# A change to a kernel

A Trainium2 kernel in raw Bass. Each change is traced through the code before it is run; then its result is given, and at the end why.

## The inputs

From the reference program:

~~~python
kernel_name = 'mk_xattn_ffn_d1_seqx_r8_ae4e09'
~~~

The reference program's inputs, by name, type and shape:

~~~text
x: float32 [8, 128, 128]
ctx_1024: float32 [8, 128, 128]
L0_xattn_wq: float32 [128, 128]
L0_xattn_bq: float32 [128]
L0_xattn_wk: float32 [128, 128]
L0_xattn_bk: float32 [128]
L0_xattn_wv: float32 [128, 128]
L0_xattn_bv: float32 [128]
L0_xattn_wo: float32 [128, 128]
L0_xattn_bo: float32 [128]
L0_ffn_norm_scale: float32 [128]
L0_ffn_gate_w: float32 [32, 128]
L0_ffn_gate_b: float32 [32]
L0_ffn_w1: float32 [32, 256, 128]
L0_ffn_b1: float32 [32, 256]
L0_ffn_w2: float32 [32, 128, 128]
L0_ffn_b2: float32 [32, 128]
~~~

## The kernel

This version passes the check below. Parts that the changes do not touch are left out, as marked.

~~~python
from contextlib import ExitStack
import numpy as np
import concourse.bass as bass
from concourse import mybir
F32 = mybir.dt.float32
BF16 = mybir.dt.bfloat16
I32 = mybir.dt.int32
U32 = mybir.dt.uint32
ALU = mybir.AluOpType
ACT = mybir.ActivationFunctionType
AX = mybir.AxisListType
P = 128
B = 8
D = 128
H = 16
DK = D // H
G = 4
HP = H // 2
E = 32
K = 4
FF = 128
TOK = B * P
C = 64
UNITS = 64
TILES = 48
PAIRS = TILES // 2
FIRST = E
SINGLES = E // 2
DOUBLE = UNITS - TILES
WB = 8
PE_ROWS = (1, 3, 5, 7)
U = 4
ITEMS = [(0,), (1,)] + [(2 * q, 2 * q + 1) for q in range(1, PAIRS)]
START = 3
BEFORE = [sum(map(len, ITEMS[:i])) for i in range(len(ITEMS) + 1)]
PARTS = ((0, 1), (1, 4), (4, 8))
ROW = D + 4
LIMIT = 7.0
ROUND = 3.0 * 2.0 ** 22
ALPHA = 1.702
EPS = 1e-5
C_ID, C_TRI, C_IOTA, C_BASE, C_CODE, C_P, C_DUMMY = 0, 128, 256, 288, 320, 352, 353
C_PAIR = C_DUMMY + TILES
C_NEXT, C_HALF, C_PART, C_MASK = C_PAIR + 1, C_PAIR + 2, C_PAIR + 3, C_PAIR + 4
C_BQ, C_BK, C_BV, C_END = C_MASK + 4, C_MASK + 8, C_MASK + 9, C_MASK + 11
C_BQF = C_MASK + 10
GH = H // G
SLOTS = 3
SUMMED = B - 3
def sent_back(i):
    return 16 * sum(len(ITEMS[j]) for j in range(i % U, i + 1, U))
def fetched(q):
    return 32 * (q // U + 1) - (16 if q % U == 0 else 0)
def shape_constants(bq, bk, bv):
    c = np.zeros((P, C_END), np.float32)
# ... lines 56 to 58 left out
    c[:, C_IOTA:C_IOTA + E] = np.arange(E)
    c[:, C_BASE:C_BASE + E] = TOK * np.arange(E)
    b, k = np.meshgrid(np.arange(B), np.arange(K), indexing="ij")
    c[:, C_CODE:C_CODE + B * K] = (b * P * K + k).reshape(-1)[None, :] + K * p[:, None]
    c[:, C_P] = p
    c[:, C_DUMMY:C_DUMMY + TILES] = K * TOK + C * E + P * np.arange(TILES)[None, :] + p[:, None]
    c[:, C_NEXT] = p + 1
    c[:, C_HALF] = p % C
    c[:, C_PART] = np.where(p < 3 * E, p % E, -1)
    c[:, C_PAIR] = p % 32 // 2
    c[:, C_MASK:C_MASK + GH] = p[:, None] // DK % GH == np.arange(GH)[None, :]
    c[p, C_BQ + p // DK % GH] = bq
    c[:, C_BK] = bk
    c[:, C_BV] = bv
    c[:, C_BQF] = bq
    return c
def blank_rows():
    r = np.zeros((C, E, ROW), np.float32)
    r[:, :, D] = K * TOK + C * np.arange(E)[None, :] + np.arange(C)[:, None]
    return r
def build(nc, x, ctxT, wqkvT, woT, bo, scale, gateT, gate_b, w12T, b12, blank, consts, out):
    ctx = ExitStack()
    def sb(name, shape, dt=F32):
        return ctx.enter_context(nc.sbuf_tensor(name, shape, dt))
    def sem(name):
        return ctx.enter_context(nc.semaphore(name))
    with ctx:
        routed = nc.dram_tensor("routed", (E * TOK, ROW), F32, kind="Internal").ap()
        returned = nc.dram_tensor("returned", (K * TOK + C * E + TILES * P, D), F32, kind="Internal").ap()
        x_sb = sb("x_sb", [P, B, D])
        xbo = sb("xbo", [P, B, D])
        cT_all = sb("cT_all", [P, B, P])
        yT_all = sb("yT_all", [P, B, P])
        wqkv_sb = sb("wqkv_sb", [P, 3 * D])
        wo_sb = sb("wo_sb", [P, D])
        bo_sb = sb("bo_sb", [P, D])
        sc_sb = sb("sc_sb", [P, D])
        gate_sb = sb("gate_sb", [P, E])
        gb_sb = sb("gb_sb", [P, E])
        g_sb = sb("g_sb", [P, E])
        cst = sb("cst", [P, C_END])
        w12_sb = sb("w12_sb", [P, E, 2 * FF + D])
        wb = sb("wb", [P, WB, 2, 2 * FF + D])
        b_sb = sb("b_sb", [3 * E, 2 * FF + D])
        b_res = sb("b_res", [2 * E, 2, 2 * FF + D])
        bias_tab = sb("bias_tab", [P, 2 * FF + D], BF16)
        oh_first = sb("oh_first", [P, E], BF16)
        oh_unit = sb("oh_unit", [P, UNITS], BF16)
        tri_bf = sb("tri_bf", [P, P], BF16)
        sel = sb("sel", [P, GH, P], BF16)
        id_bf = sb("id_bf", [P, P], BF16)
        less_base = sb("less_base", [P, E], BF16)
        bo_full = sb("bo_full", [P, D])
        ones_bf = sb("ones_bf", [P, P], BF16)
        ones_f = sb("ones_f", [P, P])
        ident = cst[:, C_ID:C_ID + P]
        st1 = sb("st1", [P, B, 6])
        mv1 = sb("mv1", [P, B, 2])
        ve1 = sb("ve1", [P, B])
        rs1 = sb("rs1", [P, B])
        half_neg = sb("half_neg", [P, B])
        y_all = sb("y_all", [P, B, D])
        kT_sb = sb("kT_sb", [P, B, P])
        qm = sb("qm", [P, B, GH, P])
        diag_w = qm[:, 0:len(PE_ROWS), :, :]
        v_ext = sb("v_ext", [P, 2, H, 32])
        table_ahead = sb("table_ahead", [P, 1])
        mx = sb("mx", [P, G, 32], BF16)
        mx_words = mx[:, :, :].bitcast(F32)
        mx_parts = mx[:, :, :].rearrange("p g (c two) -> p g c two", two=2)
        mT_sb = sb("mT_sb", [P, P], BF16)
        pT = sb("pT", [P, 2, 2, HP // 2, P])
        oT = sb("oT", [P, G, P])
        rden = sb("rden", [P, H, 1])
        on = sb("on", [P, D])
        onT = sb("onT", [P, P])
        x2 = sb("x2", [P, B, D])
        st2 = sb("st2", [P, 6])
        mv2 = sb("mv2", [P, 2])
        ve2 = sb("ve2", [P, 1])
        rs2 = sb("rs2", [P, 1])
        xr = sb("xr", [P, B, D])
        st3 = sb("st3", [P, B, 6])
        mv3 = sb("mv3", [P, B, 2])
        ve3 = sb("ve3", [P, B])
        rs3 = sb("rs3", [P, B])
        a3 = sb("a3", [P, B])
        c3 = sb("c3", [P, B])
        tmp = sb("tmp", [P, D])
        rows = sb("rows", [P, SLOTS, K, ROW])
        tT = sb("tT", [P, P])
        top = sb("top", [P, B, 8])
        topi = sb("topi", [P, 8], U32)
        ew = sb("ew", [P, B, K])
        sw = sb("sw", [P, B])
        rsw = sb("rsw", [P, B])
        w_all = sb("w_all", [P, B, K])
        hot = sb("hot", [P, K, E])
        m_bf = sb("m_bf", [P, B - SUMMED, E], BF16)
        m_sum = sb("m_sum", [P, E], BF16)
        pl_hot = sb("pl_hot", [P, K, E])
        pos = sb("pos", [P, SLOTS, K], U32)
        cnt = sb("cnt", [UNITS, E])
        share = sb("share", [UNITS, E])
        whole = sb("whole", [UNITS, E])
        nt = sb("nt", [UNITS, E])
        ones_e = sb("ones_e", [UNITS, E])
        incl = sb("incl", [UNITS, E])
        excl = sb("excl", [UNITS, E])
        past = sb("past", [UNITS, E])
        plan = sb("plan", [UNITS, 4])
        ecol = sb("ecol", [UNITS, 1])
        e_hot = sb("e_hot", [UNITS, E])
        junk = sb("junk", [UNITS, 2, E])
        base_i = sb("base_i", [UNITS, 1])
        cnt_i = sb("cnt_i", [UNITS, 1])
        a_i = sb("a_i", [UNITS, 1])
        m_i = sb("m_i", [UNITS, 1])
        r0_i = sb("r0_i", [UNITS, 1])
        diag = sb("diag", [UNITS, 4, UNITS])
        tab = sb("tab", [1, 2, UNITS], I32)
        inv = sb("inv", [P, 3, TILES])
        aside = sb("aside", [P, TILES])
        xt = sb("xt", [P, TILES, ROW])
        xtT = sb("xtT", [P, 2, 2, P])
        glu = sb("glu", [P, 2, 2, FF])
        lin = sb("lin", [P, 2, 2, FF])
        sg = sb("sg", [P, 2, 2, FF])
        gs = sb("gs", [P, 2, 2, FF])
        hid = sb("hid", [P, 2, 2, FF])
        hidT = sb("hidT", [P, 2, 2, P])
        dest_all = sb("dest_all", [P, TILES], U32)
        fin = w12_sb[:, :, :].rearrange("p e c -> p (e c)")[:, 0:B * K * D].rearrange("p (b k d) -> p b k d", b=B, k=K)
        acc = y_all
        y_slots = [pT[:, i // 2, 1, 2 * (i % 2):2 * (i % 2) + 2, :] for i in range(U)]
        scores = [ctx.enter_context(nc.psum_tensor(f"scores{i}", [P, 1024], F32)) for i in range(2)]
        bank = [scores[0][:, 0:512], scores[0][:, 512:1024], scores[1][:, 0:512], scores[1][:, 512:1024]]
        bank += [ctx.enter_context(nc.psum_tensor(f"bank{i}", [P, 512], F32))[:, :] for i in range(4, 8)]
        mT_ps = [bank[4][:, 0:P], bank[6][:, 0:P]]
        v_ps = bank[7][:, 0:2 * D].rearrange("p (r d) -> p r d", r=2)
        onT_ps = bank[6][:, P:2 * P]
        wo_ps = bank[5][:, P:P + D]
        tT_ps = bank[5][:, 2 * P:3 * P]
        g_ps = bank[5][:, 3 * P:3 * P + E]
        rank_ps = bank[6][:, 2 * P:2 * P + E]
        bo_ps = bank[5][:, 0:P]
        tT_late = bank[1][:, 0:P]
        g_late = bank[0][:, 0:E]
        cst_ld = sem("cst_ld")
        qa_mm = sem("qa_mm")
        qb_mm = sem("qb_mm")
        kT_mm = sem("kT_mm")
        v_mm = sem("v_mm")
        qa_done = sem("qa_done")
        qb_done = sem("qb_done")
        kT_done = sem("kT_done")
        max_done = [sem("max_done0"), sem("max_done1")]
        split_done = [sem("split_done0"), sem("split_done1")]
        bo_mm = sem("bo_mm")
        bo_done = sem("bo_done")
        mT_mm = [sem("mT_mm0"), sem("mT_mm1")]
        mT_done = [sem("mT_done0"), sem("mT_done1")]
        rows_done = sem("rows_done")
        wqkv_ld = sem("wqkv_ld")
        ln_ld = sem("ln_ld")
        wo_ld = sem("wo_ld")
        ffw_ld = sem("ffw_ld")
        bias_ld = sem("bias_ld")
        filled = sem("filled")
        const_set = sem("const_set")
        pool_set = sem("pool_set")
        st1_done = sem("st1_done")
        mv1_done = sem("mv1_done")
        pool_turn = sem("pool_turn")
        dve_turn = sem("dve_turn")
        ve1_done = sem("ve1_done")
        rs1_done = sem("rs1_done")
        xbo_done = sem("xbo_done")
        bres_done = sem("bres_done")
        btab_set = sem("btab_set")
        btab_part = sem("btab_part")
        wb_ld = [sem(f"wb_ld{i}") for i in range(WB // 2)]
        y_done = sem("y_done")
        yT_mm = sem("yT_mm")
        yT_done = sem("yT_done")
        v_done = sem("v_done")
        x_ld = [sem(f"x_ld{i}") for i in range(3)]
        c_ld = [sem(f"c_ld{i}") for i in range(3)]
        s_mm = [sem("s_mm0"), sem("s_mm1")]
        st_mm = [sem("st_mm0"), sem("st_mm1")]
        exp_done = [sem("exp_done0"), sem("exp_done1")]
        pv_mm = sem("pv_mm")
        oT_done = sem("oT_done")
        o_mm = sem("o_mm")
        rden_done = sem("rden_done")
        on_done = sem("on_done")
        onT_mm = sem("onT_mm")
        onT_done = sem("onT_done")
        wo_mm = sem("wo_mm")
        x2_done = sem("x2_done")
        st2_done = sem("st2_done")
        mv2_done = sem("mv2_done")
        ve2_done = sem("ve2_done")
        rs2_done = sem("rs2_done")
        tmp_done = sem("tmp_done")
        code_set = sem("code_set")
        tT_mm = sem("tT_mm")
        tT_done = sem("tT_done")
        gate_mm = sem("gate_mm")
        g_done = sem("g_done")
        top_done = sem("top_done")
        topi_done = sem("topi_done")
        hot_done = sem("hot_done")
        m_done = sem("m_done")
        rank_mm = sem("rank_mm")
        msum_done = sem("msum_done")
        plhot_done = sem("plhot_done")
        pos_done = sem("pos_done")
        st3_done = sem("st3_done")
        mv3_done = sem("mv3_done")
        ve3_done = sem("ve3_done")
        rs3_done = sem("rs3_done")
        a3_done = sem("a3_done")
        xr_done = sem("xr_done")
        wsub_done = sem("wsub_done")
        ew_done = sem("ew_done")
        sw_done = sem("sw_done")
        rsw_done = sem("rsw_done")
        w_done = sem("w_done")
        sent = [sem(f"sent{i}") for i in range(SLOTS)]
        cnt_mm = sem("cnt_mm")
        plan_step = sem("plan_step")
        diag_done = sem("diag_done")
        plan_mm = sem("plan_mm")
        tab_done = sem("tab_done")
        inv_done = sem("inv_done")
        aside_done = sem("aside_done")
        first_ld = sem("first_ld")
        xa_ld = [sem(f"xa_ld{i}") for i in range(U)]
        xs_ld = [sem("xs_ld0"), sem("xs_ld1")]
        xb_ld = [sem("xb_ld0"), sem("xb_ld1")]
        xtT_mm = sem("xtT_mm")
        xtT_done = sem("xtT_done")
        h_mm = sem("h_mm")
        glu_done = sem("glu_done")
        lin_done = sem("lin_done")
        sg_done = sem("sg_done")
        gs_done = sem("gs_done")
        hid_done = sem("hid_done")
        hidT_mm = sem("hidT_mm")
        hidT_done = sem("hidT_done")
        y_mm = sem("y_mm")
        ysb_done = sem("ysb_done")
        code_done = sem("code_done")
        back = [sem(f"back{i}") for i in range(U)]
        fin_ld = [sem(f"fin_ld{b}") for b in range(B)]
        diag_w_done = sem("diag_w_done")
        weighed_mm = sem("weighed_mm")
        acc_done = [sem(f"acc_done{b}") for b in range(B)]
        out_st = sem("out_st")
        block = ctx.enter_context(nc.Block())
        def counts_of(e):
            return m_bf[:, max(e - SUMMED, 0), :]
        def table(engine, kind, row, start, count, top):
            _, vals = nc.values_load_multi_w_load_instructions(
                tab[0:1, row, bass.ds(start, count)], engines=(kind,), min_val=0, max_val=top,
                skip_runtime_bounds_check_because="the plan clamps the expert to E-1 and the row to the expert's")
            return list(vals)
        def load_starts(engine, j):
            starts = routed.rearrange("(e r) c -> r e c", e=E)[0:C]
            if j >= 2:
                engine.wait_ge(xs_ld[j % 2], 16 * (j // 2))
            engine.dma_start(xt[C:P, 4 * j:4 * j + 4, :], starts[:, 4 * j:4 * j + 4, :]).then_inc(xs_ld[j % 2], 16)
        def load_kept(engine, b):
            src = returned[0:K * TOK, :].rearrange("(b p k) d -> b p k d", k=K, p=P)
            engine.dma_start(fin[:, b, :, :], src[b]).then_inc(fin_ld[b], 16)
        def store_out(engine, b):
            engine.wait_ge(acc_done[b], K)
            engine.dma_start(out[b * P:(b + 1) * P, :], acc[:, b, :]).then_inc(out_st, 16)
        def weighted_sum(engine, bs):
            engine.wait_ge(w_done, 1)
            engine.wait_ge(xr_done, B)
            for k in range(K):
                for b in bs:
                    if k:
                        engine.wait_ge(acc_done[b], k)
                    else:
                        engine.wait_ge(fin_ld[b], 16)
                    engine.scalar_tensor_tensor(out=acc[:, b, :], in0=fin[:, b, k, :], scalar=w_all[:, b, k:k + 1],
                                                in1=acc[:, b, :] if k else xr[:, b, :],
                                                op0=ALU.mult, op1=ALU.add).then_inc(acc_done[b], 1)
        @block.sync
        def _(sp):
# ... lines 352 to 370 left out
            for q in range(PAIRS):
                d = q - SINGLES
                if d >= 0:
# ... lines 374 to 376 left out
                    row_q = row_d[0:2]
                else:
                    if q % 2 == 0 and q >= 4:
                        row_a = table(sp, mybir.EngineType.SP, 1, 2 * q, 4, E * TOK - C)
                    first = 2 * (q % 2) if q >= 4 else 2 * q
                    row_q = row_a[first:first + 2]
                if q >= U:
                    sp.wait_ge(xa_ld[q % U], fetched(q - U))
                for h in range(2):
                    landed = first_ld if q == 0 and h == 0 else xa_ld[q % U]
                    sp.dma_start(xt[0:C, 2 * q + h, :], routed[bass.ds(row_q[h], C), :]).then_inc(landed, 16)
                if q % 2 == 1 and 1 < q < SINGLES - 1:
# ... lines 389 to 402 left out
        def _(pool):
            pool.memset(half_neg[:, :], -0.5).then_inc(pool_set, 1)
            pool.memset(v_ext[:, :, :, :], 0.0).then_inc(pool_set, 1)
            pool.memset(mx[:, :, :], 0.0).then_inc(pool_set, 1)
            pool.memset(rows[:, :, :, D:ROW], 0.0).then_inc(pool_set, 1)
            pool.memset(bias_tab[:, :], 0.0).then_inc(btab_set, 1)
# ... lines 409 to 411 left out
            def root_one(i):
                lo, hi = PARTS[i]
                pool.wait_ge(ve1_done, i + 1)
                pool.tensor_tensor(rs1[:, lo:hi], ve1[:, lo:hi], half_neg[:, 0:hi - lo], ALU.pow).then_inc(rs1_done, 1)
            def add_bo(lo, hi):
                pool.wait_ge(bo_done, 1)
                for b in range(lo, hi):
                    pool.tensor_tensor(xbo[:, b, :], x_sb[:, b, :], bo_full[:, :], ALU.add).then_inc(xbo_done, 1)
# ... lines 420 to 436 left out
            def split_again():
                pool.wait_ge(s_mm[0], 4)
                pool.wait_ge(btab_part, 2)
                pool.wait_ge(bres_done, 1)
                pool.tensor_tensor(b_res[0:E, 1, :], b_res[0:E, 0, :], bias_tab[0:E, :], ALU.subtract).then_inc(bres_done, 1)
            def scatter(r, ks):
                pool.wait_ge(rows_done, r + 1)
                pool.wait_ge(pos_done, r + 1)
                pool.wait_ge(filled, 16)
                pool.sem_inc(pool_turn, 1)
                for k in ks:
                    pool.indirect_dma_start(
                        out=routed, out_offset=bass.IndirectOffsetOnAxis(ap=pos[:, r % SLOTS, k:k + 1], axis=0),
                        in_=rows[:, r % SLOTS, k, :], in_offset=None).then_inc(sent[r % SLOTS], 16)
            def root(c):
                if c >= 1:
                    pool.wait_ge(rows_done, c)
                    pool.wait_ge(g_done, c)
                if c < B - 2:
                    pool.wait_ge(mv2_done, c + 1)
                    pool.tensor_scalar(ve2[:, :], mv2[:, 1:2], 1.0 + EPS, EPS * EPS, ALU.mult,
                                       ALU.add).then_inc(ve2_done, 1)
                pool.wait_ge(ve2_done, c + 1)
                pool.tensor_tensor(rs2[:, :], ve2[:, :], half_neg[:, 0:1], ALU.pow).then_inc(rs2_done, 1)
            def write_codes(r):
                if r >= SLOTS:
                    pool.wait_ge(sent[r % SLOTS], 16 * K * (r // SLOTS))
                pool.sem_inc(pool_turn, 1)
                pool.tensor_copy(rows[:, r % SLOTS, :, D], cst[:, C_CODE + K * r:C_CODE + K * (r + 1)]).then_inc(code_set, 1)
            def add_counts(r):
                pool.wait_ge(rank_mm, r + 1)
                pool.tensor_tensor(m_sum[:, :], m_sum[:, :], counts_of(r), ALU.add).then_inc(msum_done, 1)
                pool.wait_ge(code_set, r + 1)
# ... lines 470 to 502 left out
        def _(act):
# ... lines 504 to 510 left out
            def copy(dst, src):
                return act.activation(dst, src, ACT.Copy)
            def by_row(src):
                return src.rearrange("p (b s) -> p b s", s=P)
            def take_y(i, src):
                lo, hi = PARTS[i]
                act.wait_ge(yT_mm, i + 1)
                copy(yT_all[:, lo:hi, :], by_row(src)).then_inc(yT_done, 1)
            def take_q(src):
                act.wait_ge(qa_mm, 1)
                for j in range(GH // 2):
                    act.activation(qm[:, 4:8, j, :], by_row(src), ACT.Identity, bias=cst[:, C_BQ + j:C_BQ + j + 1],
                                   scale=cst[:, C_MASK + j:C_MASK + j + 1]).then_inc(qa_done, 1)
            def take_k(i, src):
                lo, hi = PARTS[i]
                act.wait_ge(kT_mm, i + 1)
                act.activation(kT_sb[:, lo:hi, :], by_row(src), ACT.Identity,
                               bias=cst[:, C_BK:C_BK + 1]).then_inc(kT_done, 1)
            def take_v(r):
                act.wait_ge(v_mm, max(r + 1, 2))
                copy(v_ext[:, r % 2, :, 0:DK], v_ps[:, r % 2, :].rearrange("p (h d) -> p h d", h=H)).then_inc(v_done, 1)
            def round_bias(i):
                n = (3 - i) * E
                if i == 0:
                    act.wait_ge(bias_ld, 16)
                    act.wait_ge(btab_set, 1)
                else:
                    act.wait_ge(bres_done, i)
                src = b_res[0:n, i - 1, :] if i else b_sb[:, :]
                copy(bias_tab[0:n, :], src).then_inc(btab_part, 1)
            def exp_half(half, r):
                act.wait_ge(st_mm[half], r + 1)
                act.activation(pT[:, half, :, :, :], scores[half][:, :].rearrange("p (j i s) -> p j i s", j=2, i=HP // 2),
                               ACT.Exp, scale=float(DK) ** -0.5).then_inc(exp_done[half], 1)
            take_y(0, bank[0][:, 0:P])
            act.wait_ge(cst_ld, 16)
            take_k(0, bank[4][:, 0:P])
            def take_x2(c):
                act.wait_ge(tmp_done, c + 1)
                copy(x2[:, c, :], wo_ps).then_inc(x2_done, 1)
            def write_rows(c):
                if c >= SLOTS:
                    act.wait_ge(sent[c % SLOTS], 16 * K * (c // SLOTS))
                act.wait_ge(rs2_done, c + 1)
                act.activation(rows[:, c % SLOTS, :, 0:D], tmp[:, None, :].to_broadcast([P, K, D]), ACT.Copy,
                               scale=rs2[:, 0:1]).then_inc(rows_done, 1)
            def take_on(c):
                act.wait_ge(onT_mm, c + 1)
                copy(onT[:, :], onT_ps).then_inc(onT_done, 1)
            def take_o(b):
                act.wait_ge(pv_mm, b + 1)
                copy(oT[:, :, :], bank[7]).then_inc(oT_done, 1)
            def take_t(c, src):
                act.wait_ge(tT_mm, c + 1)
                copy(tT[:, :], src).then_inc(tT_done, 1)
            for s in range(B):
# ... lines 567 to 571 left out
                if b >= 0:
                    exp_half(1, b)
                act.wait_ge(mT_mm[0], a + 1)
                copy(mT_sb[0:64, :], mT_ps[0][0:64, :]).then_inc(mT_done[0], 1)
                if s == 0:
                    take_k(1, bank[6][:, P:4 * P])
# ... lines 578 to 588 left out
                if c >= 1:
                    take_t(c, tT_ps)
                act.wait_ge(mT_mm[1], a + 1)
                copy(mT_sb[64:128, :], mT_ps[1][64:128, :]).then_inc(mT_done[1], 1)
                if s == 0:
                    take_k(2, bank[7])
                    round_bias(0)
                if 1 <= a < B - 1:
                    take_v(a + 1)
                if s == 1:
                    take_q(bank[5])
                if c == 0:
                    take_x2(c)
                    take_t(c, tT_ps)
                    write_rows(c)
                if s in (2, 4):
                    round_bias(s // 2)
            take_on(B - 2)
            exp_half(1, B - 1)
            take_o(B - 1)
            take_t(B - 2, tT_late)
            take_x2(B - 2)
            write_rows(B - 2)
            take_on(B - 1)
            take_t(B - 1, tT_late)
            take_x2(B - 1)
            write_rows(B - 1)
            act.wait_ge(wsub_done, 1)
            act.activation(ew[:, :, :], ew[:, :, :], ACT.Exp).then_inc(ew_done, 1)
            act.activation(table_ahead[:, :], half_neg[:, 0:1], ACT.Sigmoid)
            for i in range(SLOTS):
                act.wait_ge(sent[i], 16 * K * len(range(i, B, SLOTS)))
            load_starts(act, 0)
            load_starts(act, 1)
            def take_rows(i):
                act.wait_ge(xtT_mm, i + 1)
                n = len(ITEMS[i])
                copy(xtT[:, i % 2, 0:n, :], bank[4 + i % 2][:, 0:n * P].rearrange("p (h s) -> p h s", h=n)).then_inc(xtT_done, 1)
            def pstep(i):
                par = i % 2
                if 1 <= i < START:
                    take_rows(i + 1)
                if i >= 1:
                    for h in range(len(ITEMS[i - 1])):
                        act.wait_ge(hidT_mm, BEFORE[i - 1] + h + 1)
                        copy(hidT[:, 1 - par, h, :], bank[6 + h][:, 0:P]).then_inc(hidT_done, 1)
                if START <= i < len(ITEMS) - 1:
                    take_rows(i + 1)
                if i < len(ITEMS):
                    n = len(ITEMS[i])
                    act.wait_ge(glu_done, i + 1)
                    act.activation(sg[:, par, 0:n, :], glu[:, par, 0:n, :], ACT.Sigmoid, scale=ALPHA).then_inc(sg_done, 1)
                if i >= 1:
                    n = len(ITEMS[i - 1])
                    act.wait_ge(y_mm, i)
                    if i - 1 >= U:
                        act.wait_ge(back[(i - 1) % U], sent_back(i - 1 - U))
                    copy(y_slots[(i - 1) % U][:, 0:n, :],
                         bank[3 - par][:, 0:n * D].rearrange("p (h d) -> p h d", h=n)).then_inc(ysb_done, 1)
            def fetch(u):
                if u % 4 == 0:
                    second.extend(table(act, mybir.EngineType.Activation, 0, TILES + u, 4, E - 1))
                act.dma_start(wb[:, u // 2, u % 2, :], w12T[:, bass.ds(second[u], 1), :]).then_inc(wb_ld[u // 4], 16)
            def spread_weights(j):
                if j == 0:
                    act.wait_ge(w_done, 1)
                for m in (2 * j, 2 * j + 1):
                    r, k = m // K, m % K
                    act.activation(diag_w[:, r, k, :], ident, ACT.Copy,
                                   scale=w_all[:, PE_ROWS[r], k:k + 1]).then_inc(diag_w_done, 1)
            second = []
            act.wait_ge(tab_done, 1)
            take_rows(0)
            take_rows(1)
            for i in range(len(ITEMS) + 1):
                pstep(i)
                if 4 <= i < 4 + 2 * WB:
                    fetch(i - 4)
                if SINGLES <= i < SINGLES + 8:
                    spread_weights(i - SINGLES)
            for i in range(len(ITEMS) - U, len(ITEMS)):
                act.wait_ge(back[i % U], sent_back(i))
            for b in PE_ROWS:
                load_kept(act, b)
            for i, b in enumerate(PE_ROWS):
                act.wait_ge(weighed_mm, i + 1)
                copy(acc[:, b, :], bank[i][:, 0:D]).then_inc(acc_done[b], K)
                store_out(act, b)
        @block.tensor
        def _(pe):
            def busy(k, b=7):
                for _ in range(k):
                    pe.matmul(bank[b], ones_bf[:, :], ones_bf[:, None, :].to_broadcast([P, 4, P]), start=True, stop=True)
            pe.wait_ge(const_set, 1)
            busy(9)
            def turn_y(i, dst):
                lo, hi = PARTS[i]
                pe.wait_ge(y_done, hi)
                for b in range(lo, hi):
                    ins = pe.transpose(dst[:, (b - lo) * P:(b - lo + 1) * P], y_all[:, b, :], ident)
                ins.then_inc(yT_mm, 1)
            def project_k(i, dst):
                lo, hi = PARTS[i]
                pe.wait_ge(c_ld[i], 16)
                pe.matmul(dst, wqkv_sb[:, D:2 * D], cT_all[:, lo:hi, :], start=True, stop=True).then_inc(kT_mm, 1)
            def project_q(i, dst):
                lo, hi = PARTS[i]
                pe.wait_ge(yT_done, i + 1)
                return pe.matmul(dst, wqkv_sb[:, 0:D], yT_all[:, lo:hi, :], start=True, stop=True)
            def project_v(r):
                pe.matmul(v_ps[:, r % 2, :], cT_all[:, r, :], wqkv_sb[:, 2 * D:3 * D], start=True, stop=True).then_inc(v_mm, 1)
            def group(g):
                return slice(32 * g, 32 * g + 32)
            def plain(g, r, j):
                return pe.matmul(bank[g][:, j * P:(j + 1) * P], qm[group(g), r, j, :], kT_sb[group(g), r, :],
                                 start=True, stop=True)
            def shift(g, j):
                pe.matmul(bank[g][:, j * P:(j + 1) * P], sel[group(g), j, :], mT_sb[group(g), :], start=True, stop=False)
            def shifted(g, r, j):
                return pe.matmul(bank[g][:, j * P:(j + 1) * P], kT_sb[group(g), r, :], qm[group(g), r, j, :],
                                 start=False, stop=True)
            def scores_block(half, row_plain, row_shifted):
                mine, other = (2 * half, 2 * half + 1), (2 - 2 * half, 3 - 2 * half)
                last = None
                for i in range(2 * GH):
                    if row_plain is not None and i < GH:
                        for g in mine:
                            last = plain(g, row_plain, i)
                        if i == GH - 1:
                            last.then_inc(s_mm[half], 1)
                    if row_shifted is not None:
                        for g in other:
                            if i % 2 == 0:
                                shift(g, i // 2)
                            else:
                                last = shifted(g, row_shifted, i // 2)
                        if i == 2 * GH - 1:
                            last.then_inc(st_mm[1 - half], 1)
            def weigh_values(half, par):
                for g in range(2):
                    for j in range(GH):
                        ins = pe.matmul(bank[7][32 * j:32 * j + 32, (2 * half + g) * P:(2 * half + g + 1) * P],
                                        v_ext[:, par, GH * (2 * half + g) + j, :], pT[:, half, g, j, :], start=True, stop=True)
                return ins
            def turn_max(half, r):
                pe.wait_ge(split_done[half], r + 1)
                pe.matmul(mT_ps[half][64 * half:64 * half + 64, :], mx[:, 2 * half:2 * half + 2, :], id_bf[:, :],
                          start=True, stop=True).then_inc(mT_mm[half], 1)
            def turn_on(c):
                pe.wait_ge(on_done, c + 1)
                pe.transpose(onT_ps, on[:, :], ident).then_inc(onT_mm, 1)
            def project_o(c):
                pe.wait_ge(xbo_done, c + 1)
                pe.matmul(wo_ps, ident, xbo[:, c, :], start=True, stop=False)
                pe.wait_ge(onT_done, c + 1)
                pe.matmul(wo_ps, onT[:, :], wo_sb[:, :], start=False, stop=True).then_inc(wo_mm, 1)
            def rank(e):
                pe.wait_ge(m_done, e + 1)
                pe.wait_ge(msum_done, min(e, SUMMED) + 2)
                pe.matmul(rank_ps, tri_bf[:, :], counts_of(e), start=True, stop=False)
                for late in range(SUMMED, e):
                    pe.matmul(rank_ps, ones_bf[:, :], counts_of(late), start=False, stop=False)
                pe.matmul(rank_ps, ones_bf[:, :], m_sum[:, :], start=False, stop=True).then_inc(rank_mm, 1)
            def turn_o(b):
                pe.wait_ge(oT_done, b + 1)
                for g in range(G):
                    ins = pe.transpose(bank[4][:, g * P:(g + 1) * P], oT[:, g, :], ident)
                ins.then_inc(o_mm, 1)
            def turn_t(c, dst):
                pe.wait_ge(tmp_done, c + 1)
                pe.transpose(dst, tmp[:, :], ident).then_inc(tT_mm, 1)
            def gate(c, dst):
                pe.wait_ge(tT_done, c + 1)
                pe.matmul(dst, tT[:, :], gate_sb[:, :], start=True, stop=True).then_inc(gate_mm, 1)
            pe.wait_ge(wqkv_ld, 16)
            project_k(0, bank[4][:, 0:P])
            pe.wait_ge(cst_ld, 16)
            turn_y(0, bank[0])
            busy(1)
            project_q(0, bank[2][:, 0:P]).then_inc(qb_mm, 1)
            busy(2)
            for s in range(B):
                a, b, c, e = s, s - 1, s - 2, s - 3
                if s == 0:
                    pe.wait_ge(kT_done, 1)
                    pe.wait_ge(qb_done, 1)
                if s == 1:
                    pe.wait_ge(kT_done, 2)
                    pe.wait_ge(qb_done, 4)
                if s == 4:
                    pe.wait_ge(qa_done, 2)
                    pe.wait_ge(qb_done, 8)
                if b >= 0:
                    pe.wait_ge(exp_done[0], b + 1)
                    pe.wait_ge(mT_done[1], b + 1)
                scores_block(0, a, b if b >= 0 else None)
                if s == 0:
                    scores_block(1, 0, None)
                    turn_y(1, bank[5])
                    project_k(1, bank[6][:, P:4 * P])
                    project_v(0)
                    project_v(1)
                    pe.wait_ge(const_set, 4)
                    turn_max(0, 0)
                    project_q(1, bank[5][:, 0:3 * P]).then_inc(qb_mm, 1)
                if s == 1:
                    pe.wait_ge(const_set, 5)
                    pe.wait_ge(wo_ld, 32)
                    pe.matmul(bo_ps, cst[:, C_BV:C_BV + 1].to_broadcast([P, P]), wo_sb[:, :],
                              start=True, stop=True).then_inc(bo_mm, 1)
                    pe.wait_ge(kT_done, 3)
                if c >= 0:
                    turn_on(c)
                if b >= 0:
                    if b >= 1:
                        pe.wait_ge(oT_done, b)
                    pe.wait_ge(v_done, b + 2 if b + 2 < B else B)
                    weigh_values(0, b % 2)
                if c >= 0:
                    if c >= 1:
                        pe.wait_ge(g_done, c)
                        project_o(c)
                if s >= 1:
                    turn_max(0, a)
                if b >= 0:
                    pe.wait_ge(exp_done[1], b + 1)
                    weigh_values(1, b % 2).then_inc(pv_mm, 1)
                if e >= 0:
                    rank(e)
                pe.wait_ge(mT_done[0], a + 1)
                scores_block(1, a if s else None, a)
                if s == 0:
                    pe.wait_ge(kT_done, 2)
                    turn_max(1, 0)
                    pe.wait_ge(v_done, 2)
                    project_k(2, bank[7])
                else:
                    if s == 1:
                        pe.wait_ge(bo_done, 1)
                        turn_y(2, bank[5])
                    if c == 0:
                        pe.wait_ge(qa_done, 2)
                        pe.wait_ge(qb_done, 8)
                        project_o(0)
                    turn_o(b)
                    if a < B - 1:
                        project_v(a + 1)
                    if c >= 1:
                        pe.wait_ge(x2_done, c + 1)
                        turn_t(c, tT_ps)
                    if e >= 0:
                        pe.wait_ge(plhot_done, e + 1)
                    turn_max(1, a)
                    if s == 1:
                        project_q(2, bank[5]).then_inc(qa_mm, 1)
                    if c == 0:
                        pe.wait_ge(x2_done, 1)
                        turn_t(c, tT_ps)
                    if c >= 0:
                        gate(c, g_ps)
            pe.wait_ge(exp_done[0], B)
            pe.wait_ge(mT_done[1], B)
            turn_on(B - 2)
            scores_block(0, None, B - 1)
            pe.wait_ge(onT_done, B - 1)
            rank(B - 3)
            pe.wait_ge(g_done, B - 2)
            project_o(B - 2)
            pe.wait_ge(oT_done, B - 1)
            weigh_values(0, (B - 1) % 2)
            pe.wait_ge(exp_done[1], B)
            weigh_values(1, (B - 1) % 2).then_inc(pv_mm, 1)
            turn_t(B - 2, tT_late)
            busy(1, 3)
            turn_o(B - 1)
            gate(B - 2, g_late)
            busy(2, 3)
            pe.wait_ge(plhot_done, B - 2)
            turn_on(B - 1)
            pe.wait_ge(x2_done, B - 1)
            busy(2, 3)
            project_o(B - 1)
            rank(B - 2)
            busy(3, 3)
            turn_t(B - 1, tT_late)
            busy(2, 3)
            pe.wait_ge(g_done, B - 1)
            gate(B - 1, g_late)
            busy(5, 3)
            pe.wait_ge(plhot_done, B - 1)
            rank(B - 1)
            pe.matmul(bank[7][0:UNITS, 0:E], ones_bf[:, 0:UNITS], m_sum[:, :], start=True, stop=False)
            for late in range(SUMMED, B):
                pe.matmul(bank[7][0:UNITS, 0:E], ones_bf[:, 0:UNITS], counts_of(late), start=False, stop=False)
            pe.matmul(bank[7][0:UNITS, 0:E], ones_bf[:, 0:UNITS], less_base[:, :], start=False, stop=True).then_inc(cnt_mm, 1)
            pe.wait_ge(plan_step, 2)
            busy(9)
            pe.wait_ge(diag_done, 1)
            pe.wait_ge(plhot_done, B)
            pe.matmul(bank[6][:, 0:4 * UNITS], ones_f[0:UNITS, :], diag[:, :, :], start=True, stop=True).then_inc(plan_mm, 1)
            def turn_rows(i):
                q = ITEMS[i][0] // 2
                if i == 0:
                    pe.wait_ge(first_ld, 16)
                else:
                    pe.wait_ge(xa_ld[q % U], fetched(q))
                if q >= SINGLES:
                    pe.wait_ge(xb_ld[(q - SINGLES) % 2], 32 * ((q - SINGLES) // 2 + 1))
                else:
                    pe.wait_ge(xs_ld[q // 2 % 2], 16 * (q // 4 + 1))
                for h, t in enumerate(ITEMS[i]):
                    ins = pe.transpose(bank[4 + i % 2][:, h * P:(h + 1) * P], xt[:, t, 0:D], ident)
                ins.then_inc(xtT_mm, 1)
            def bias(dst, t, cols):
                q, h = t // 2, t % 2
                u = TILES + 2 * (q - SINGLES) + h
                hot_b = oh_unit[:, u:u + 1] if q >= SINGLES else oh_first[:, t:t + 1]
                pe.matmul(dst[0:C, :], oh_unit[:, t:t + 1].to_broadcast([P, C]), bias_tab[:, cols], start=True, stop=False)
                pe.matmul(dst[C:P, :], hot_b.to_broadcast([P, C]), bias_tab[:, cols], start=True, stop=False)
            def product(dst, t, src, cols):
                q, h = t // 2, t % 2
                w_b = wb[:, q - SINGLES, h, cols] if q >= SINGLES else w12_sb[:, t, cols]
                pe.matmul(dst[0:C, :], src[:, 0:C], w12_sb[:, bass.ds(first_of[t], 1), cols], start=False, stop=True)
                return pe.matmul(dst[C:P, :], src[:, C:P], w_b, start=False, stop=True)
            def pstep(i):
                par = i % 2
                if i < len(ITEMS):
                    tiles = ITEMS[i]
                    q = tiles[0] // 2
                    if q >= SINGLES:
                        pe.wait_ge(wb_ld[(q - SINGLES) // 2], 64)
                    pe.wait_ge(xtT_done, i + 1)
                    if i >= 2:
                        pe.wait_ge(lin_done, i - 1)
                    for h, t in enumerate(tiles):
                        dst = bank[par][:, h * 2 * FF:(h + 1) * 2 * FF]
                        bias(dst, t, slice(0, 2 * FF))
                        ins = product(dst, t, xtT[:, par, h, :], slice(0, 2 * FF))
                    ins.then_inc(h_mm, 1)
                    if tiles[-1] % 4 == 3 and tiles[-1] < TILES - 1:
                        first_of.extend(table(pe, mybir.EngineType.PE, 0, tiles[-1] + 1, 4, E - 1))
                if 1 <= i < START:
                    pe.wait_ge(xtT_done, i)
                    turn_rows(i + 1)
                if i >= 1:
                    if i == 1:
                        pe.wait_ge(inv_done, 5)
                    if i >= 3:
                        pe.wait_ge(ysb_done, i - 2)
                    sums = [bank[3 - par][:, h * D:(h + 1) * D] for h in range(len(ITEMS[i - 1]))]
                    bias(sums[0], ITEMS[i - 1][0], slice(2 * FF, 2 * FF + D))
                    pe.wait_ge(hid_done, i)
                    if i >= 2:
                        pe.wait_ge(hidT_done, BEFORE[i - 1])
                    for h in range(len(ITEMS[i - 1])):
                        pe.transpose(bank[6 + h][:, 0:P], hid[:, 1 - par, h, :], ident).then_inc(hidT_mm, 1)
                    if START <= i < len(ITEMS) - 1:
                        pe.wait_ge(xtT_done, i)
                        turn_rows(i + 1)
                    for h, t in enumerate(ITEMS[i - 1]):
                        if h:
                            bias(sums[h], t, slice(2 * FF, 2 * FF + D))
                        pe.wait_ge(hidT_done, BEFORE[i - 1] + h + 1)
                        ins = product(sums[h], t, hidT[:, 1 - par, h, :], slice(2 * FF, 2 * FF + D))
                    ins.then_inc(y_mm, 1)
            pe.wait_ge(ffw_ld, 16 * B)
            pe.wait_ge(btab_set, 3)
            pe.wait_ge(btab_part, 3)
            busy(14)
            pe.wait_ge(tab_done, 1)
            pe.wait_ge(inv_done, 1)
            first_of = table(pe, mybir.EngineType.PE, 0, 0, 4, E - 1)
            busy(10)
            for i in range(SLOTS):
                pe.wait_ge(sent[i], 16 * K * len(range(i, B, SLOTS)))
            busy(12)
            turn_rows(0)
            turn_rows(1)
            for i in range(len(ITEMS) + 1):
                pstep(i)
            busy(20)
            pe.wait_ge(diag_w_done, K * len(PE_ROWS))
            pe.wait_ge(xr_done, B)
            pe.wait_ge(lin_done, len(ITEMS))
            pe.wait_ge(ysb_done, len(ITEMS))
            for i, b in enumerate(PE_ROWS):
                pe.matmul(bank[i][:, 0:D], ident, xr[:, b, :], start=True, stop=False)
            busy(24)
            for i, b in enumerate(PE_ROWS):
                pe.wait_ge(fin_ld[b], 16)
                for k in range(K):
                    ins = pe.matmul(bank[i][:, 0:D], diag_w[:, i, k, :], fin[:, b, k, :], start=False, stop=k == K - 1)
                ins.then_inc(weighed_mm, 1)
        @block.vector
        def _(dve):
            dve.memset(ones_bf[:, :], 1.0).then_inc(const_set, 1)
            dve.memset(ones_f[:, :], 1.0).then_inc(const_set, 1)
            def stats(lo, hi):
                for b in range(lo, hi):
                    dve.bn_stats(st1[:, b, :], x_sb[:, b, :]).then_inc(st1_done, 1)
            def variance(lo, hi):
                for b in range(lo, hi):
                    dve.wait_ge(st1_done, b + 1)
                    dve.bn_aggr(mv1[:, b, :], st1[:, b, :]).then_inc(mv1_done, 1)
                dve.wait_ge(mv1_done, hi)
                dve.tensor_scalar(ve1[:, lo:hi], mv1[:, lo:hi, 1], EPS, None, ALU.add).then_inc(ve1_done, 1)
            def normalise(i):
                dve.wait_ge(rs1_done, i + 1)
                for b in range(*PARTS[i]):
                    dve.tensor_scalar(y_all[:, b, :], x_sb[:, b, :], mv1[:, b, 0:1], rs1[:, b:b + 1],
                                      ALU.subtract, ALU.mult).then_inc(y_done, 1)
            def take_q(r, src, js):
                shape = [P, js.stop - js.start, P]
                dve.scalar_tensor_tensor(out=qm[:, r, js, :], in0=src[:, None, :].to_broadcast(shape),
                                         scalar=cst[:, C_BQF:C_BQF + 1],
                                         in1=cst[:, C_MASK + js.start:C_MASK + js.stop, None].to_broadcast(shape),
                                         op0=ALU.add, op1=ALU.mult).then_inc(qb_done, 1)
# ... lines 1006 to 1015 left out
            normalise(1)
            dve.tensor_copy(id_bf[:, :], ident).then_inc(const_set, 1)
            dve.tensor_scalar(sel[:, :, :], cst[:, C_IOTA:C_IOTA + GH, None].to_broadcast([P, GH, P]),
                              cst[:, C_PAIR:C_PAIR + 1], -1.0, ALU.is_equal, ALU.mult).then_inc(const_set, 1)
            def row_max(half, r):
                mine = slice(2 * half, 2 * half + 2)
                dve.wait_ge(s_mm[half], r + 1)
                if r >= 1:
                    dve.wait_ge(mT_mm[half], r)
                dve.tensor_reduce(mx_words[:, mine, 0:GH], scores[half][:, :].rearrange("p (g j t) -> p g j t", g=2, j=GH),
                                  AX.X, ALU.max).then_inc(max_done[half], 1)
                dve.wait_ge(max_done[half], r + 1)
                dve.tensor_tensor(mx_parts[:, mine, 0:GH, 0], mx_words[:, mine, 0:GH], mx_parts[:, mine, 0:GH, 1],
                                  ALU.subtract).then_inc(split_done[half], 1)
            def row_counts(e):
                dve.wait_ge(hot_done, e + 1)
                if e <= SUMMED:
                    dve.wait_ge(msum_done, e + 2)
                with nc.allow_low_precision(reason="sums of at most four zeros and ones are exact"):
                    dve.tensor_reduce(counts_of(e), hot[:, :, :].rearrange("p k e -> p e k"), AX.X,
                                      ALU.add).then_inc(m_done, 1)
            def row_stats(c):
                dve.wait_ge(wo_mm, c + 1)
                dve.bn_stats(st2[:, :], wo_ps).then_inc(st2_done, 1)
                dve.wait_ge(st2_done, c + 1)
                if c >= 1:
                    dve.wait_ge(ve2_done, c)
                dve.bn_aggr(mv2[:, :], st2[:, :]).then_inc(mv2_done, 1)
                if c >= B - 2:
                    dve.wait_ge(mv2_done, c + 1)
                    dve.wait_ge(rs2_done, c)
                    dve.tensor_scalar(ve2[:, :], mv2[:, 1:2], 1.0 + EPS, EPS * EPS, ALU.mult, ALU.add).then_inc(ve2_done, 1)
            def row_scaled(c):
                dve.wait_ge(mv2_done, c + 1)
                if c >= 1:
                    dve.wait_ge(tT_mm, c)
                    dve.wait_ge(rows_done, c)
                dve.scalar_tensor_tensor(out=tmp[:, :], in0=wo_ps, scalar=mv2[:, 0:1],
                                         in1=sc_sb[:, :], op0=ALU.subtract, op1=ALU.mult).then_inc(tmp_done, 1)
            def row_places(e):
                dve.wait_ge(rank_mm, e + 1)
                dve.tensor_tensor(pl_hot[:, :, :], hot[:, :, :], rank_ps[:, None, :].to_broadcast([P, K, E]),
                                  ALU.mult).then_inc(plhot_done, 1)
                dve.wait_ge(plhot_done, e + 1)
                if e >= SLOTS:
                    dve.wait_ge(sent[e % SLOTS], 16 * K * (e // SLOTS))
                with nc.allow_low_precision(reason="row numbers below 2**15 are exact"):
                    dve.tensor_reduce(pos[:, e % SLOTS, :], pl_hot[:, :, :], AX.X, ALU.add).then_inc(pos_done, 1)
            def row_values(b):
                o16 = bank[4].rearrange("p (h d) -> p h d", h=H)
                dve.wait_ge(o_mm, b + 1)
                dve.reciprocal(rden[:, :, :], o16[:, :, DK:DK + 1]).then_inc(rden_done, 1)
                dve.wait_ge(rden_done, b + 1)
                if b >= 1:
                    dve.wait_ge(onT_mm, b)
                dve.tensor_tensor(on[:, :].rearrange("p (h d) -> p h d", h=H), o16[:, :, 0:DK],
                                  rden[:, :, :].to_broadcast([P, H, DK]), ALU.mult).then_inc(on_done, 1)
# ... lines 1073 to 1234 left out
            def residual(b):
                if b == 0:
                    dve.wait_ge(rs3_done, 1)
                    dve.tensor_scalar(a3[:, :], rs3[:, :], 1.0, None, ALU.add).then_inc(a3_done, 1)
                    dve.tensor_tensor(c3[:, :], mv3[:, :, 0], rs3[:, :], ALU.mult).then_inc(a3_done, 1)
                    dve.wait_ge(a3_done, 2)
                dve.tensor_scalar(xr[:, b, :], x2[:, b, :], a3[:, b:b + 1], c3[:, b:b + 1],
                                  ALU.mult, ALU.subtract).then_inc(xr_done, 1)
# ... lines 1243 to 1249 left out
def kernel(x, ctx_1024, L0_xattn_wq, L0_xattn_bq, L0_xattn_wk, L0_xattn_bk, L0_xattn_wv, L0_xattn_bv,
# ... lines 1251 to 1257 left out
    arrays = {
# ... lines 1259 to 1266 left out
        "b12": np.tile(np.concatenate([b1, b2], axis=1), (3, 1)),
# ... lines 1268 to 1272 left out
    args = {k: nc.dram_tensor(f"in_{k}", v.shape, mybir.dt.from_np(v.dtype), kind="ExternalInput").ap()
            for k, v in arrays.items()}
    out = nc.dram_tensor("out_0", (TOK, D), F32, kind="ExternalOutput").ap()
# ... lines 1276 to 1279 left out
~~~

## The check

Each version is built for the chip and then run in the instruction-level simulator with its race detector on. The run must end, and the outputs must be finite and agree with the reference within bounds. A version can fail by a data race, a semaphore race, a deadlock, NaN or inf, wrong values, a read of memory that it has not written, or a refusal by the build. The simulator fills memory that was never written with NaN and refuses most reads of bytes that still belong to an earlier tile.

## Change 1, to the kernel above

~~~diff
--- before.py
+++ after.py
@@ -732,8 +732,11 @@
                 return ins
             def turn_max(half, r):
                 pe.wait_ge(split_done[half], r + 1)
-                pe.matmul(mT_ps[half][64 * half:64 * half + 64, :], mx[:, 2 * half:2 * half + 2, :], id_bf[:, :],
-                          start=True, stop=True).then_inc(mT_mm[half], 1)
+                if r == 0:
+                    pe.matmul(mT_ps[half][64 * half:64 * half + 64, :], mx[:, 2 * half:2 * half + 2, :], id_bf[:, :],
+                              start=True, stop=True).then_inc(mT_mm[half], 1)
+                else:
+                    pe.matmul(mT_ps[half], mx[:, :, :], id_bf[:, :], start=True, stop=True).then_inc(mT_mm[half], 1)
             def turn_on(c):
                 pe.wait_ge(on_done, c + 1)
                 pe.transpose(onT_ps, on[:, :], ident).then_inc(onT_mm, 1)
@@ -797,8 +800,6 @@
                     pe.matmul(bo_ps, cst[:, C_BV:C_BV + 1].to_broadcast([P, P]), wo_sb[:, :],
                               start=True, stop=True).then_inc(bo_mm, 1)
                     pe.wait_ge(kT_done, 3)
-                if c >= 0:
-                    turn_on(c)
                 if b >= 0:
                     if b >= 1:
                         pe.wait_ge(oT_done, b)
@@ -846,9 +847,9 @@
                         turn_t(c, tT_ps)
                     if c >= 0:
                         gate(c, g_ps)
+                    turn_on(b)
             pe.wait_ge(exp_done[0], B)
             pe.wait_ge(mT_done[1], B)
-            turn_on(B - 2)
             scores_block(0, None, B - 1)
             pe.wait_ge(onT_done, B - 1)
             rank(B - 3)
~~~

### Trace

1. The hunks in order.
- Hunk 1: `turn_max(half, r)` keeps its 64-column form for r = 0. For r ≥ 1 it reads all of `mx[:, :, :]` and writes all 128 partitions of `mT_ps[half]`, which is bank 4 or bank 6, columns 0:128.
- Hunk 2: `turn_on(c)` after `scores_block(0, ...)` goes away, along with its wait on `on_done`.
- Hunk 3: `turn_on(b)` goes to the end of the `else` branch, so s = 1..7 gives b = 0..6. The later `turn_on(B - 2)` is removed. It touches `on`, bank 6 columns 128:256, `on_done` and `onT_mm`.

2. Shapes of the wide matmul. `mx` is [128, 4, 32], so 128 stationary columns, and `id_bf` gives 128 moving columns. The output is 128 x 128 fp32 = 512 bytes per partition, inside one bank. Both operands are BF16 in SBUF. Group g lands on partitions 32g..32g+31, as before, so `mT_ps[0][0:64]` and `mT_ps[1][64:128]` hold the same values as before.

3. Does the wide read race with DVE on the other half of `mx`? At s = 3, `turn_max(0, 3)` reads half 1, last written by `row_max(1, 2)`. `turn_max(1, 2)` had waited for `split_done[1]` ≥ 3. The next writer, `row_max(1, 3)`, waits for `s_mm[1]` ≥ 4, raised by `scores_block(1, 3, 3)`, later on PE. For `turn_max(1, 3)`, half 0 is rewritten by `row_max(0, 4)`, which needs `s_mm[0]` ≥ 5, also from a later PE matmul. The Trainium skill's TensorE page says matmuls start and complete in program order, so both are ordered. At s = 1 half 1 holds row 0, already waited for through `split_done[1]` ≥ 1.

4. Does the wider output hit bank 4 while DVE reads `o16`? `turn_o(b)` fills bank 4 and `row_values(b)` reads it before raising `on_done`. `turn_on(b)` now waits for `on_done` ≥ b + 1 at the end of that iteration, before the next `turn_max(0, ...)`. That closes it despite hunk 2.

5. Count of turns: before, c = 0..5 in the loop plus 6 after it, then 7. Now b = 0..6 in the loop, then `turn_on(B - 1)`. `onT_mm` still reaches 8, in order. `on` is rewritten only after `onT_mm` ≥ b. The old `onT_ps` was read by `take_on(c)`, and `project_o(c)` waited for `onT_done` ≥ c + 1 before the new turn.

6. Can the earlier wait deadlock? PE now needs `on_done` ≥ b + 1 before `scores_block(0, a + 1, ...)`. `row_values(b)` needs `o_mm` ≥ b + 1, raised by `turn_o(b)` earlier in the same iteration, and `onT_mm` ≥ b, already there. If DVE had `row_max(0, a + 1)` ahead of `row_values(b)`, it would be a cycle. The DVE loop is left out, so this stays a risk without a printed line behind it.

7. What else uses bank 6 where `turn_on(b)` now stands? Take s = 3: a = 3, b = 2, c = 1. PE runs `turn_max(1, 3)`, raising `mT_mm[1]` to 4, then `gate(1, g_ps)`, then `turn_on(2)`. ACT on `mT_mm[1]` ≥ 4 runs `copy(mT_sb[64:128, :], mT_ps[1][64:128, :])`, reading bank 6 in quadrants 2 and 3. `turn_on(2)` writes `onT_ps`, bank 6 on all four quadrants.

8. Is that pair ordered? In the old place the turn came after `pe.wait_ge(mT_done[1], b + 1)` of the next iteration, which is exactly this copy. Now that wait follows the turn. `gate(1)` waits for `tT_done` ≥ 2, but ACT issues `take_t(c, tT_ps)` before the copy when c ≥ 1. `on_done` ≥ 3 comes from `row_values(2)`, whose waits are `o_mm`, `rden_done` and `onT_mm`, none raised by ACT. At s = 2 the pair happens to be closed, since for c = 0 `take_t` follows the copy. From s = 3 to 7 no printed wait closes it.

9. Do disjoint columns help? The copy reads columns 0:128 and the transpose writes 128:256. The skill's PSUM page says a collision is by bank and 32-partition quadrant, with disjoint columns included, so they do not. The kernel guards other bank sharings likewise, such as `mT_done[0]` before `turn_o` in bank 4.

10. The other bank 6 reader, `row_places(e)` on `rank_ps`, is covered by `pe.wait_ge(plhot_done, e + 1)` before `turn_max(1, a)`. The later `rank` follows `project_o(c)` with its `onT_done` wait.

11. Weighing: the wide matmul is sound in values and ordering. The moved `turn_on(b)` has lost the `mT_done[1]` wait, leaving a PE write and an ACT read in the same bank and quadrants unordered. A PSUM bank conflict is the expected report. A deadlock through the unseen DVE order ranks second.

Verdict before the run: it fails with a data race (chance of passing: 12 in 100).

### Result

The version failed with a data race.

~~~text
PsumBankConflict: PSUM bank conflict (core 0): PE WRITE(bank6) and the earlier Activation READ(bank6) both use PSUM bank 6, partitions 64-95, and nothing orders them: the earlier instruction is Activation instruction #23 and engine PE is only synchronized with Activation instructions through #22.
Prior Instruction I-1113 : ACT Activation wait:S[mT_mm1]>=2 out=[dt.bfloat16@mT_sb_set+8192:[[128, 64], [1, 128]]] in=[dt.float32@bank6_set+32768:[[512, 64], [1, 128]], 0, 1, 0] func=ActivationFunctionType.Copy  update:S[mT_done1]++1
Current Instruction I-1870 :  PE Matmult wait:S[on_done]>=1 out=[dt.float32@bank6_set+128:[[512, 128], [1, 128]]] in=[dt.float32@cst_set:[[416, 128], [1, 128]], dt.float32@on_set:[[128, 128], [1, 128]]] start_tensor_calc=True stop_tensor_calc=True is_transpose=True tile_size=(128, 128) tile_position=(0, 0)  update:S[onT_mm]++1
~~~

## Trying a fix

Steps 7 and 8 found this missing wait. The message shows it already at s = 1: `turn_on(0)`, `on_done` >= 1, against the bank 6 copy after `mT_mm1` >= 2. That copy is Activation #23, while PE knows only #22. The moved turn needs `mT_done[1]` >= a + 1 first.

~~~diff
--- before.py
+++ after.py
@@ -848,4 +848,5 @@
                     if c >= 0:
                         gate(c, g_ps)
+                    pe.wait_ge(mT_done[1], a + 1)
                     turn_on(b)
             pe.wait_ge(exp_done[0], B)
~~~

The wait puts each copy from bank 6 before the transpose into it, for s = 1 to 7. PE already waits for the same count before the next `scores_block(0, ...)`, and the original turn came after it, so it adds no cycle. The reported transpose had passed `on_done` >= 1, which weakens the deadlock worry of step 6. A different unseen DVE order in later iterations, or a hidden race of the wide matmul, remains the risk. Chance of passing: 88 in 100.

The patched version passed the check.

The run confirms that `pe.wait_ge(mT_done[1], a + 1)` closes the pair and that the moved turn ends without a deadlock; the patched version was not run on a chip. The patch cures the fault and keeps all three hunks. It gives up the overlap of the transpose with the copy, which the bank forbids anyway. The same wait before the next `scores_block(0, ...)` now holds nothing back. No run tested the wide matmul alone.

## Why change 1 failed

The rule comes from the PSUM page of the Trainium skill: a TensorE write and a ScalarE read in one bank and quadrant at once raise `PSUM_COLLISION`, disjoint columns included, and can spoil the read. Before the change, `turn_on(c)` and `turn_on(B - 2)` stood behind the `mT_done[1]` wait at the head of the iteration or after the loop. A chip would be harmed whenever the two overlap (not run).

The trace in hindsight. The forecast was right. Steps 7 to 9 decided it: the lost `mT_done[1]` wait and the rule by bank and quadrant. Step 8 is incomplete: it places the gap "From s = 3 to 7" and clears s = 2, and never runs s = 1. There c = -1, so no `gate` stands between `turn_max(1, 1)` and `turn_on(0)`. Step 6 rested on the left-out DVE loop. The patched version keeps `turn_on(b)` at the end of the iteration and ran to the end, so that deadlock doubt is settled for the simulator. The wide matmul of steps 2 and 3 also stands in the patched version.

To carry over. When a PE write is moved ahead of a semaphore wait, list every ScalarE or VectorE read or write in its PSUM bank and quadrants that the wait had covered, disjoint columns included, and run the first trip, where optional steps such as `gate` are absent.
